# A change to a kernel

A Trainium2 kernel in raw Bass. Each change is traced through the code before it is run; then its result is given, and at the end why.

## The inputs

From the reference program:

~~~python
kernel_name = 'mk_decoder_postln_d1_seqx_r4_be1f2b'
~~~

The reference program's inputs, by name, type and shape:

~~~text
x: float32 [16, 128, 256]
ctx_1024: float32 [16, 128, 256]
L0_attn_Wq: float32 [256, 256]
L0_attn_bq: float32 [256]
L0_attn_Wk: float32 [256, 256]
L0_attn_bk: float32 [256]
L0_attn_Wv: float32 [256, 256]
L0_attn_bv: float32 [256]
L0_attn_Wo: float32 [256, 256]
L0_attn_bo: float32 [256]
L0_attn_ln_g: float32 [256]
L0_attn_ln_b: float32 [256]
L0_xattn_Wq: float32 [256, 256]
L0_xattn_bq: float32 [256]
L0_xattn_Wk: float32 [256, 256]
L0_xattn_bk: float32 [256]
L0_xattn_Wv: float32 [256, 256]
L0_xattn_bv: float32 [256]
L0_xattn_Wo: float32 [256, 256]
L0_xattn_bo: float32 [256]
L0_ffn_wg1: float32 [256, 64]
L0_ffn_bg1: float32 [64]
L0_ffn_wg2: float32 [64, 8]
L0_ffn_w_in: float32 [8, 256, 512]
L0_ffn_w_out: float32 [8, 512, 256]
~~~

## The kernel

This version passes the check below. Parts that the changes do not touch are left out, as marked.

~~~python
from contextlib import ExitStack
import numpy as np
import concourse.bass as bass
from concourse import mybir
f32 = mybir.dt.float32
f16 = mybir.dt.float16
bf16 = mybir.dt.bfloat16
ACT = mybir.ActivationFunctionType
ALU = mybir.AluOpType
AX = mybir.AxisListType
NB, S, D = 16, 128, 256
NH, DH = 16, 16
NE, HID, G = 8, 512, 64
P = 128
# ... lines 15 to 20 stand in the diff
CQV, CK, CO, CQ2, CK2, CV2, CO2 = 0, 512, 768, 1024, 1280, 1536, 1792
NPW = 2048
RQV, RO, RV2, RO2, NROW = 0, 512, 768, 1024, 1280
VK, VK2, VQ2, VG, VB, NVEC = 0, 2, 4, 6, 8, 10
def decoder_layer(nc, x, ctx, wpack, rows, vecs, wg1, bg1, wg2, w_in, w_out, out):
    es = ExitStack()
    with es:
        def sb(name, shape, dt=f32):
            return es.enter_context(nc.sbuf_tensor(name, shape, dt))
        def pair(name, shape, dt=f32):
            return [sb(f"{name}{i}", shape, dt) for i in range(2)]
        def sem(name):
            return es.enter_context(nc.semaphore(name))
# ... lines 34 to 47 stand in the diff
        wl = sb("wl", [P, KC, NPW], f16)
        X = pair("X", [P, D])
        C = pair("C", [P, D])
        XTh = pair("XTh", [P, KC, P], f16)
        XTl = pair("XTl", [P, KC, P], f16)
        QV = pair("QV", [P, 2 * D])
        qmax = pair("qmax", [P, NH])
        QS = pair("QS", [P, D])
        QE = pair("QE", [P, D])
        kmax = pair("kmax", [P, KC])
        knb = pair("knb", [P, KC])
# ... lines 59 to 61 left out
        QKT = pair("QKT", [P, 2 * KC, P])
        ST = pair("ST", [P, KC, P + 8])
        qrec = pair("qrec", [P, NH])
        ON = pair("ON", [P, D])
        OL = pair("OL", [P, D])
        OTh = pair("OTh", [P, KC, P], f16)
        OTl = pair("OTl", [P, KC, P], f16)
        XB = pair("XB", [P, D])
        bst = [pair(f"bst{n}_", [P, 6]) for n in range(3)]
        mv = [pair(f"mv{n}_", [P, 2]) for n in range(3)]
        nmu = [pair(f"nmu{n}_", [P, 1]) for n in range(3)]
        veps = [pair(f"veps{n}_", [P, 1]) for n in range(3)]
        rstd = [pair(f"rstd{n}_", [P, 1]) for n in range(3)]
        CTh = pair("CTh", [P, KC, P], f16)
        CTl = pair("CTl", [P, KC, P], f16)
        R1 = pair("R1", [P, D])
        X1 = pair("X1", [P, D])
# ... lines 79 to 90 stand in the diff
        EXl = pair("EXl", [P, 4, 4, P], f16)
        r2 = pair("r2", [P, NH])
        O2 = pair("O2", [P, D])
        O2Th = pair("O2Th", [P, KC, P], f16)
        O2Tl = pair("O2Tl", [P, KC, P], f16)
        R2 = pair("R2", [P, D])
        X2 = pair("X2", [P, D])
        X2all = sb("X2all", [P, NB, D])
        X2Th = sb("X2Th", [P, KC, NB * P], f16)
        X2Tl = sb("X2Tl", [P, KC, NB * P], f16)
# ... lines 101 to 107 left out
        wg1_f = sb("wg1_f", [P, KC, G])
        wg1h = sb("wg1h", [P, KC, G], f16)
        wg1l = sb("wg1l", [P, KC, G], f16)
        bg1_c = sb("bg1_c", [G, 1])
        wg2_f = sb("wg2_f", [G, NE])
        GG = sb("GG", [G, NB * P])
        L = sb("L", [P, NB, NE])
        lmax = sb("lmax", [P, NB])
        LE = sb("LE", [P, NB, NE])
        lsum = sb("lsum", [P, NB])
        lrec = sb("lrec", [P, NB])
        PR = sb("PR", [P, NB, NE])
        lower = sb("lower", [P, NE, NE])
        gates = sb("gates", [P, NB, NE])
        gates_v = gates[:].rearrange("p b (i q) -> p b i q", q=2)
        rank = sb("rank", [P, NB, NE])
        scratch = stage[:, :, :].rearrange("p k n -> p (k n)")
# ... lines 125 to 127 left out
        EWH = pair("EWH", [P, 2048], f16)
        EWL = pair("EWL", [P, 2048], f16)
        HF = scratch[:, 2048:4096].rearrange("p (h t) -> p h t", h=HC)
        HH = [t[:].rearrange("p u j t -> p u (j t)") for t in EXh]
        HL = [t[:].rearrange("p u j t -> p u (j t)") for t in EXl]
        fst = sb("fst", [P, NB, 6])
        fmv = sb("fmv", [P, NB, 2])
        fnm = sb("fnm", [P, NB])
        fve = sb("fve", [P, NB])
        frs = sb("frs", [P, NB])
        bank = [es.enter_context(nc.psum_tensor(f"bank{i}", [P, 512], f32)) for i in range(8)]
        def chunks(t, n, w=P):
            return t[:, 0:n * w].rearrange("p (c w) -> p c w", c=n)
        s_w_ld = [sem(f"s_w_ld{q}") for q in range(4)]
        s_rows_ld, s_vec_ld, s_g_ld = sem("s_rows_ld"), sem("s_vec_ld"), sem("s_g_ld")
        s_cst, s_cstb = sem("s_cst"), sem("s_cstb")
        s_prep = sem("s_prep")
        s_lnb, s_bo_ps = sem("s_lnb"), sem("s_bo_ps")
        s_bo_fold, s_wo_fold = sem("s_bo_fold"), sem("s_wo_fold")
        s_wsp_h, s_wsp_l = sem("s_wsp_h"), sem("s_wsp_l")
        s_xld = [sem(f"s_xld{p}") for p in range(2)]
        s_cld = [sem(f"s_cld{p}") for p in range(2)]
        s_xT, s_xTh, s_xTl, s_xb = sem("s_xT"), sem("s_xTh"), sem("s_xTl"), sem("s_xb")
        s_qv_ps, s_k_ps, s_qv_sb, s_qmax = sem("s_qv_ps"), sem("s_k_ps"), sem("s_qv_sb"), sem("s_qmax")
        s_km, s_knb, s_ke, s_qs = sem("s_km"), sem("s_knb"), sem("s_ke"), sem("s_qs")
        s_qe, s_krec, s_qk_ps, s_qkT = sem("s_qe"), sem("s_krec"), sem("s_qk_ps"), sem("s_qkT")
        s_st_ps, s_st, s_o_ps, s_qrec = sem("s_st_ps"), sem("s_st"), sem("s_o_ps"), sem("s_qrec")
        s_on, s_ln0, s_onT, s_onTh = sem("s_on"), sem("s_ln0"), sem("s_onT"), sem("s_onTh")
        s_onTl = sem("s_onTl")
        s_bs = [sem(f"s_bs{n}") for n in range(3)]
        s_mv = [sem(f"s_mv{n}") for n in range(3)]
        s_nm = [sem(f"s_nm{n}") for n in range(3)]
        s_ve = [sem(f"s_ve{n}") for n in range(3)]
# ... lines 161 to 168 stand in the diff
        s_o2, s_o2T, s_o2Th, s_o2Tl = sem("s_o2"), sem("s_o2T"), sem("s_o2Th"), sem("s_o2Tl")
        s_ao2, s_r2x, s_x2, s_x2T = sem("s_ao2"), sem("s_r2x"), sem("s_x2"), sem("s_x2T")
        s_x2Th, s_x2Tl = sem("s_x2Th"), sem("s_x2Tl")
        s_x2st = [sem(f"s_x2st{p}") for p in range(2)]
        s_g_ps, s_gg, s_l_ps, s_lsb = sem("s_g_ps"), sem("s_gg"), sem("s_l_ps"), sem("s_lsb")
        s_ewld = [sem(f"s_ewld{q}") for q in range(2)]
        s_ewh, s_ewl, s_up, s_hf = sem("s_ewh"), sem("s_ewl"), sem("s_up"), sem("s_hf")
        s_hh, s_hl, s_dn, s_acc = sem("s_hh"), sem("s_hl"), sem("s_dn"), sem("s_acc")
        s_fbs, s_fmv, s_fve, s_frs = sem("s_fbs"), sem("s_fmv"), sem("s_fve"), sem("s_frs")
        s_fy, s_outs = sem("s_fy"), sem("s_outs")
        def past(row, back):
            return not isinstance(row, int) or row >= back
        def split3(pe, dst, a_h, a_l, b_h, b_l, n=KC):
            for c in range(n):
                for i, (a, b) in enumerate(((a_h, b_h), (a_h, b_l), (a_l, b_h))):
                    last = pe.matmul(dst, a(c), b(c), start=(c == 0 and i == 0), stop=(c == n - 1 and i == 2))
            return last
        def pipeline(eng, order, emit, lag):
            def iteration(half, odd, live):
                for stream, step in order:
                    if stream in live:
                        at = odd - lag[stream]
                        emit(stream, step, 2 * half + at, at % 2, half + at // 2)
            def peeled(i):
                iteration(i // 2, i % 2, [st for st, back in lag.items() if 0 <= i - back < NB])
            for i in range(6):
                peeled(i)
            with eng.Fori(3, NB // 2) as half:
                for odd in range(2):
                    iteration(half, odd, list(lag))
            for i in range(NB, NB + 3):
                peeled(i)
        LAG = {"A": 0, "B": 1, "K": 1, "Q": 1, "V": 1, "C": 2, "D": 3}
        def steps(text):
            return [(word[0], word[1:]) for word in text.split()]
        block = es.enter_context(nc.Block())
        @block.sync
        def _(sp):
            sp.dma_start(vec[:], vecs).then_inc(s_vec_ld, 16)
            for q in range(4):
                sp.dma_start(stage[:, :, 512 * q:512 * q + 512], wpack[:, :, 512 * q:512 * q + 512])\
                  .then_inc(s_w_ld[q], 16)
                if q == 0:
                    sp.dma_start(rowb[:], rows.partition_broadcast(P)).then_inc(s_rows_ld, 16)
# ... lines 213 to 215 left out
            def emit(stream, step, b, p, half):
                if stream == "A":
# ... lines 218 to 221 left out
                    sp.dma_start(X[p][:], x_v[half, p]).then_inc(s_xld[p], 16)
# ... lines 223 to 228 left out
            pipeline(sp, steps("A D"), emit, LAG)
# ... lines 230 to 245 left out
        def _(pool):
            pool.memset(ident[:], 0.0).then_inc(s_cst, 1)
            pool.memset(identb[:], 0.0).then_inc(s_cst, 1)
            pool.memset(blockmask[:], 1.0).then_inc(s_cst, 1)
            pool.memset(pick[:], 0.0).then_inc(s_cst, 1)
            pool.memset(lower[:], 1.0).then_inc(s_cst, 1)
            pool.memset(neghalf[:], -0.5).then_inc(s_cst, 1)
            for p in range(2):
                pool.memset(NM[p][:], 0.0).then_inc(s_cst, 1)
                pool.memset(V2[p][:], 1.0).then_inc(s_cst, 1)
            pool.wait_ge(s_cst, 10)
            for t in (ident, identb):
                pool.affine_select(out=t[:], in_=t[:], compare_op=ALU.not_equal, fill=1.0, base=0,
                                   pattern=[[-1, P]], channel_multiplier=1).then_inc(s_cstb, 1)
            bm = blockmask[:].rearrange("p (g d) -> p g d", g=8)
            pool.affine_select(out=bm, in_=bm, compare_op=ALU.is_ge, fill=0.0, base=0,
                               pattern=[[-DH, 8], [0, DH]], channel_multiplier=1).then_inc(s_cstb, 1)
# ... lines 263 to 278 stand in the diff
            def emit(stream, step, b, p, half):
                if (stream, step) == ("A", "0"):
                    pool.wait_ge(s_bo_fold, 1)
                    pool.wait_ge(s_xld[p], 8 * b + 16 - 8 * p)
                    if past(b, 2):
                        pool.wait_ge(s_r1, b - 1)
                    pool.tensor_tensor(XB[p][:], X[p][:], rowb[:, RO:RO + D], ALU.add).then_inc(s_xb, 1)
                if (stream, step) == ("A", "1"):
# ... lines 287 to 289 left out
                    pool.tensor_tensor(QS[p][:].rearrange("p (h d) -> p h d", h=NH),
                                       QV[p][:, 0:D].rearrange("p (h d) -> p h d", h=NH),
                                       qmax[p][:].unsqueeze(2).to_broadcast([P, NH, DH]),
                                       ALU.subtract).then_inc(s_qs, 1)
# ... lines 294 to 297 left out
                if (stream, step) == ("B", "0"):
# ... lines 299 to 302 left out
                    norm(1, p, b, R1[p][:], X1[p][:], s_x1)
# ... lines 304 to 306 left out
                    pool.tensor_tensor(X1B[p][:], X1[p][:], rowb[:, RO2:RO2 + D], ALU.add).then_inc(s_x1b, 1)
                if stream == "C":
                    u = "abcd".index(step[1])
                    pool.wait_ge(s_exh, 4 * b + u + 1)
                    if past(b, 2):
                        pool.wait_ge(s_pv, 4 * b - 7 + u)
                    pool.tensor_tensor(EXl[p][:, u, :, :], EX[u % 2][:], EXh[p][:, u, :, :], ALU.subtract)\
                        .then_inc(s_exl, 1)
                if (stream, step) == ("D", "3"):
# ... lines 316 to 319 left out
                    norm(2, p, b, R2[p][:], X2[p][:], s_x2)
            pipeline(pool, steps("A0 C0a A1 C0b B0 D3 C0c C0d A4"), emit, LAG)
            for g in range(NB // GT):
                pool.wait_ge(s_fve, g + 1)
                pool.tensor_tensor(frs[:, GT * g:GT * g + GT], fve[:, GT * g:GT * g + GT],
                                   neghalf[:, 0:GT], ALU.pow).then_inc(s_frs, 1)
        @block.scalar
        def _(act):
            for q in range(4):
                act.wait_ge(s_w_ld[q], 16)
# ... lines 330 to 336 stand in the diff
                if (stream, step) == ("A", "0"):
                    act.wait_ge(s_xT, b + 1)
                    if past(b, 2):
                        act.wait_ge(s_k_ps, b - 1)
                    copy(XTh[p][:], chunks(bank[0], KC), s_xTh)
                if (stream, step) == ("A", "1"):
                    act.wait_ge(s_knb, b + 1)
                    if past(b, 2):
# ... lines 345 to 351 stand in the diff
                if (stream, step) == ("A", "2"):
                    act.wait_ge(s_qk_ps, b + 1)
                    if past(b, 2):
                        act.wait_ge(s_o_ps, b - 1)
                    copy(QKT[p][:], chunks(bank[1], 2 * KC), s_qkT)
                if (stream, step) == ("A", "5"):
                    act.wait_ge(s_onT, b + 1)
                    if past(b, 2):
                        act.wait_ge(s_ao_ps, b - 1)
                    copy(OTh[p][:], chunks(bank[0], KC), s_onTh)
                if (stream, step) == ("B", "0"):
                    act.wait_ge(s_cT, b + 1)
                    if past(b, 2):
                        act.wait_ge(s_v2_ps, b - 1)
                    copy(CTh[p][:], chunks(bank[3], KC), s_cTh)
                if (stream, step) == ("B", "1"):
                    act.wait_ge(s_x1T, b + 1)
                    if past(b, 2):
                        act.wait_ge(s_q2_ps, b - 1)
                    copy(X1Th[p][:], chunks(bank[2], KC), s_x1Th)
                if (stream, step) == ("B", "4"):
                    act.wait_ge(s_mT_ps, b + 1)
                    if past(b, 2):
                        act.wait_ge(s_sc, 4 * b - 4)
                    copy(MT[p][:], bank[2][:, 0:P // 2].bitcast(bf16), s_mT)
                if stream == "C":
                    u = "abcd".index(step[1])
# ... lines 379 to 402 stand in the diff
                        act.wait_ge(s_pv, 4 * b - 4)
                    copy(V2h[p][:], V2[p][:], s_v2h)
                if (stream, step) == ("D", "2"):
                    act.wait_ge(s_o2T, b + 1)
                    if past(b, 2):
                        act.wait_ge(s_ao2, b - 1)
                    copy(O2Th[p][:], chunks(bank[7], KC), s_o2Th)
# ... lines 410 to 416 stand in the diff
                               bias=bg1_c[:], scale=1.0 / WSCALE).then_inc(s_gg, 1)
            act.wait_ge(s_lsb, 2)
            act.activation(LE[:], L[:], ACT.Exp).then_inc(s_lsb, 1)
            def weights_high(e, q, part):
                act.wait_ge(s_ewld[q], 16 * e + 32 - 16 * q)
                if not (isinstance(e, int) and e < 2):
                    act.wait_ge(s_dn, 16 * (e - 1))
                for i in range(2):
                    lo = 1024 * i + 256 * part
                    act.activation(EWH[q][:, lo:lo + 256], EWF[q][:, lo:lo + 256], ACT.Copy,
                                   scale=WSCALE).then_inc(s_ewh, 1)
            for part in range(4):
                weights_high(0, 0, part)
            def expert(e, q, g, nxt):
                n = 4 * e + g
                for h in range(HC):
# ... lines 433 to 435 left out
                    act.activation(HF[:, h, :], bank[h][:, :], ACT.Gelu, scale=1.0 / WSCALE).then_inc(s_hf, 1)
# ... lines 437 to 446 left out
                for g in range(4):
                    expert(NE - 2 + q, q, g, q == 0)
        @block.vector
        def _(dve):
            chain = [0]
            def small(op):
# ... lines 453 to 469 stand in the diff
            def weights_low(q):
# ... lines 471 to 477 stand in the diff
            dve.wait_ge(s_rows_ld, 16)
            dve.tensor_tensor(rowb[:, RO:RO + D], bank[0][:, 0:D], rowb[:, RO:RO + D], ALU.add)\
               .then_inc(s_bo_fold, 1)
            for c in range(KC):
                dve.tensor_scalar(stage[:, c, CO:CO + D], stage[:, c, CO:CO + D], vec[:, VG + c:VG + c + 1],
                                  None, ALU.mult).then_inc(s_wo_fold, 1)
# ... lines 484 to 486 left out
            small(dve.tensor_scalar(wg1h[:], wg1_f[:], WSCALE, None, ALU.mult))
            dve.scalar_tensor_tensor(wg1l[:], wg1_f[:], WSCALE, wg1h[:], ALU.mult, ALU.subtract)\
               .then_inc(s_wsp_l, 1)
            def low(dst, src, high, high_done, signal, row):
                dve.wait_ge(high_done, row + 1)
                dve.tensor_tensor(dst, src, high, ALU.subtract).then_inc(signal, 1)
# ... lines 493 to 499 stand in the diff
                if past(b, 2):
                    dve.wait_ge((s_ln0, s_x1, s_x2)[n], b - 1)
                dve.tensor_scalar(veps[n][p][:], mv[n][p][:, 1:2], EPS, None, ALU.add).then_inc(s_ve[n], 1)
                dve.tensor_scalar(nmu[n][p][:], mv[n][p][:, 0:1], -1.0, None, ALU.mult).then_inc(s_nm[n], 1)
            def emit(stream, step, b, p, half):
                if (stream, step) == ("A", "0"):
                    low(XTl[p][:], chunks(bank[0], KC), XTh[p][:], s_xTh, s_xTl, b)
                if (stream, step) == ("A", "1"):
                    dve.wait_ge(s_qv_ps, b + 1)
                    if past(b, 2):
# ... lines 510 to 521 stand in the diff
                        dve.wait_ge(s_ke, 2 * b - 2)
                    dve.tensor_tensor(knb[p][:], vec[:, VK:VK + KC], kmax[p][:], ALU.subtract).then_inc(s_knb, 1)
                    dve.wait_ge(s_qv_sb, b + 1)
                    dve.tensor_reduce(qmax[p][:], QV[p][:, 0:D].rearrange("p (h d) -> p h d", h=NH), AX.X,
                                      ALU.max).then_inc(s_qmax, 1)
                if (stream, step) == ("A", "3"):
                    dve.wait_ge(s_ke, 2 * b + 2)
# ... lines 529 to 533 left out
                    for c in range(KC):
                        dve.scalar_tensor_tensor(ST[p][:, c, 0:P], bank[0][:, c * P:(c + 1) * P],
                                                 krec[p][:, c:c + 1], blockmask[:], ALU.mult, ALU.mult)\
                           .then_inc(s_st, 1)
                if (stream, step) == ("A", "4"):
                    dve.wait_ge(s_o_ps, b + 1)
                    o = chunks(bank[1], KC, P + 8)
# ... lines 541 to 545 left out
                    for c in range(KC):
                        dve.tensor_tensor(ON[p][:, c * P:(c + 1) * P].rearrange("p (h d) -> p h d", d=DH),
                                          o[:, c, 0:P].rearrange("p (h d) -> p h d", d=DH),
                                          qrec[p][:, 8 * c:8 * c + 8].unsqueeze(2).to_broadcast([P, 8, DH]),
                                          ALU.mult).then_inc(s_on, 1)
                    stats(0, p, b, ON[p][:], s_on, 2)
                if (stream, step) == ("A", "5"):
                    low(OTl[p][:], chunks(bank[0], KC), OTh[p][:], s_onTh, s_onTl, b)
                if (stream, step) == ("B", "0"):
                    low(CTl[p][:], chunks(bank[3], KC), CTh[p][:], s_cTh, s_cTl, b)
                if (stream, step) == ("B", "0r"):
                    dve.wait_ge(s_ao_ps, b + 1)
# ... lines 558 to 564 stand in the diff
                    low(X1Tl[p][:], chunks(bank[2], KC), X1Th[p][:], s_x1Th, s_x1Tl, b)
                if (stream, step) == ("V", "2"):
                    dve.wait_ge(s_v2_ps, b + 1)
# ... lines 568 to 575 stand in the diff
                        dve.wait_ge(s_pv, 4 * b - 4)
                    dve.tensor_tensor(V2l[p][:], V2[p][:], V2h[p][:], ALU.subtract).then_inc(s_v2l, 1)
                if (stream, step) == ("B", "3"):
                    if past(b, 2):
# ... lines 580 to 586 stand in the diff
                    pv = chunks(bank[4], NH, DH + 1)
                    dve.reciprocal(r2[p][:], pv[:, :, DH]).then_inc(s_r2, 1)
                    dve.wait_ge(s_r2, b + 1)
                    if past(b, 2):
                        dve.wait_ge(s_o2T, b - 1)
                    dve.tensor_tensor(O2[p][:].rearrange("p (h d) -> p h d", h=NH), pv[:, :, 0:DH],
                                      r2[p][:].unsqueeze(2).to_broadcast([P, NH, DH]), ALU.mult).then_inc(s_o2, 1)
                if (stream, step) == ("D", "2"):
                    low(O2Tl[p][:], chunks(bank[7], KC), O2Th[p][:], s_o2Th, s_o2Tl, b)
                if (stream, step) == ("D", "3"):
                    dve.wait_ge(s_ao2, b + 1)
# ... lines 598 to 609 stand in the diff
            dve.wait_ge(s_lsb, 1)
            dve.tensor_tensor(L[:], logits, lmax[:].unsqueeze(2).to_broadcast([P, NB, NE]), ALU.subtract)\
               .then_inc(s_lsb, 1)
            dve.wait_ge(s_lsb, 3)
            small(dve.tensor_reduce(lsum[:], LE[:], AX.X, ALU.add))
            small(dve.reciprocal(lrec[:], lsum[:]))
            small(dve.tensor_tensor(PR[:], LE[:], lrec[:].unsqueeze(2).to_broadcast([P, NB, NE]), ALU.mult))
            mine = PR[:].unsqueeze(3).to_broadcast([P, NB, NE, NE])
            for b in range(NB):
                small(dve.tensor_copy(CMQ[:, b, :, :], PR[:, b, :].unsqueeze(1).to_broadcast([P, NE, NE])))
            small(dve.tensor_tensor(CMP, CMQ, mine, ALU.is_equal))
            for b in range(NB):
                small(dve.tensor_tensor(CMP[:, b, :, :], CMP[:, b, :, :], lower[:], ALU.mult))
            small(dve.tensor_tensor(CMQ, CMQ, mine, ALU.is_gt))
            small(dve.tensor_tensor(CMP, CMP, CMQ, ALU.add))
            small(dve.tensor_reduce(rank[:], CMP, AX.X, ALU.add))
            small(dve.tensor_scalar(rank[:], rank[:], 1.5, 1.0 / WSCALE, ALU.is_lt, ALU.mult))
            small(dve.tensor_tensor(gates[:], PR[:], rank[:], ALU.mult))
            for p in range(2):
                dve.wait_ge(s_x2st[p], 8 * NB)
            def weights_low_e(e, q, part):
                if not (isinstance(e, int) and e < 2):
                    dve.wait_ge(s_dn, 16 * (e - 1))
                for i in range(2):
                    dve.wait_ge(s_ewh, 8 * e + 2 * part + i + 1)
                    lo = 1024 * i + 256 * part
                    dve.scalar_tensor_tensor(EWL[q][:, lo:lo + 256], EWF[q][:, lo:lo + 256], WSCALE,
                                             EWH[q][:, lo:lo + 256], ALU.mult, ALU.subtract).then_inc(s_ewl, 1)
            for part in range(4):
                weights_low_e(0, 0, part)
            def split_hidden(e, q, g, n, first):
                for h in range(HC):
# ... lines 642 to 646 left out
                    dve.tensor_tensor(HL[n_par(g)][:, h, :], HF[:, h, :], HH[n_par(g)][:, h, :], ALU.subtract)\
# ... lines 648 to 650 left out
            def accumulate(i, q, g, n):
                for t in range(GT):
# ... lines 653 to 656 left out
                    dve.scalar_tensor_tensor(X2all[:, b, :], bank[4 + t][:, 0:D], gates_v[:, b, i, q:q + 1],
                                             X2all[:, b, :], ALU.mult, ALU.add).then_inc(s_acc, 1)
# ... lines 659 to 681 left out
            for g in range(NB // GT):
# ... lines 683 to 690 left out
                dve.wait_ge(s_fmv, GT * (g + 1))
                dve.tensor_scalar(fve[:, GT * g:GT * g + GT], fmv[:, GT * g:GT * g + GT, 1], EPS, None, ALU.add)\
                   .then_inc(s_fve, 1)
            for b in range(NB):
                if b % GT == 0:
                    dve.wait_ge(s_frs, b // GT + 1)
                dve.tensor_scalar(X2all[:, b, :], X2all[:, b, :], fmv[:, b, 0:1], frs[:, b:b + 1],
# ... lines 698 to 704 stand in the diff
                last = pe.matmul(bank[0][:, 0:D], lnb_rep[:, c, :], stage[:, c, CO:CO + D],
                                 start=(c == 0), stop=(c == KC - 1))
            last.then_inc(s_bo_ps, 1)
            pe.wait_ge(s_wsp_l, 4 * KC + 1)
            def w(t, col, width):
                return lambda c: t[:, c, col:col + width]
            def feature_major(dst, col, th, tl, signal):
                for f in range(KC):
                    last = split3(pe, dst[:, f * P:(f + 1) * P],
                                  w(wh, col + f * P, P), w(wl, col + f * P, P),
                                  lambda c: th[:, c, :], lambda c: tl[:, c, :])
                last.then_inc(signal, 1)
            def token_major(dst, col, width, th, tl, signal):
                split3(pe, dst, lambda c: th[:, c, :], lambda c: tl[:, c, :],
                       w(wh, col, width), w(wl, col, width)).then_inc(signal, 1)
            def turn(dst, src, n, signal):
                for c in range(n):
                    last = pe.transpose(dst[:, c * P:(c + 1) * P], src(c), ident[:])
                last.then_inc(signal, 1)
            def emit(stream, step, b, p, half):
                if (stream, step) == ("A", "0"):
# ... lines 726 to 728 left out
                    turn(bank[0], lambda c: X[p][:, c * P:(c + 1) * P], KC, s_xT)
# ... lines 730 to 744 left out
                if (stream, step) == ("A", "3"):
                    pe.wait_ge(s_qkT, b + 1)
                    for c in range(KC):
                        last = pe.matmul(bank[0][:, c * P:(c + 1) * P], QKT[p][:, KC + c, :],
                                         QV[p][:, D + c * P:D + (c + 1) * P], start=True, stop=True)
                    last.then_inc(s_st_ps, 1)
                if (stream, step) == ("A", "4"):
                    pe.wait_ge(s_st, 2 * b + 2)
                    o = chunks(bank[1], KC, P + 8)
                    for c in range(KC):
                        last = pe.matmul(o[:, c, :], QKT[p][:, c, :], ST[p][:, c, :], start=True, stop=True)
                    last.then_inc(s_o_ps, 1)
# ... lines 757 to 764 left out
                if (stream, step) == ("B", "0c"):
                    pe.wait_ge(s_cld[p], 8 * b + 16 - 8 * p)
                    if past(b, 1):
                        pe.wait_ge(s_v2, b)
                    turn(bank[3], lambda c: C[p][:, c * P:(c + 1) * P], KC, s_cT)
                if (stream, step) == ("B", "1k"):
                    pe.wait_ge(s_cTl, b + 1)
                    feature_major(bank[3], CK2, CTh[p], CTl[p], s_k2_ps)
                if (stream, step) == ("B", "1x"):
# ... lines 774 to 817 stand in the diff
                    if past(b, 1):
                        pe.wait_ge(s_o2, b)
# ... lines 820 to 826 stand in the diff
                    last.then_inc(s_pv, 1)
                if (stream, step) == ("D", "2"):
                    pe.wait_ge(s_o2, b + 1)
                    if past(b, 1):
                        pe.wait_ge(s_x2Tl, b)
                    turn(bank[7], lambda c: O2[p][:, c * P:(c + 1) * P], KC, s_o2T)
                if (stream, step) == ("D", "3"):
# ... lines 834 to 838 left out
            pipeline(pe, steps("D2 C0a A0 B0c B0 C0b A1q D3 A1k C1a B1k C0c B1x A2 C1b B2v C0d A3 B2q D4 C1c A4 "
                              "B3a B3b B3c B3d C1d A5 B4"), emit, LAG)
            pe.wait_ge(s_x2Tl, NB)
            pe.wait_ge(s_o2, NB)
            for g in range(4):
                cols = slice(512 * g, 512 * g + 512)
                split3(pe, bank[g][0:G, :], lambda c: wg1h[:, c, :], lambda c: wg1l[:, c, :],
                       lambda c: X2Th[:, c, cols], lambda c: X2Tl[:, c, cols]).then_inc(s_g_ps, 1)
            for b in range(NB):
                if b % 4 == 0:
                    pe.wait_ge(s_gg, b // 4 + 1)
                last = pe.matmul(bank[4][:, b * NE:(b + 1) * NE], GG[:, b * P:(b + 1) * P], wg2_f[:],
                                 start=True, stop=True)
            last.then_inc(s_l_ps, 1)
            def up(e, q, g, n):
                pe.wait_ge(s_ewl, 8 * (e + 1))
                cols = slice(GW * g, GW * g + GW)
                wi_h = EWH[q][:, 0:1024].rearrange("p (k h) -> p k h", k=KC)
                wi_l = EWL[q][:, 0:1024].rearrange("p (k h) -> p k h", k=KC)
                for h in range(HC):
                    if not isinstance(n, int) or n > 0:
                        pe.wait_ge(s_hf, 4 * (n - 1) + h + 1)
                    split3(pe, bank[h][:, :],
                           lambda c: wi_h[:, c, h * P:(h + 1) * P], lambda c: wi_l[:, c, h * P:(h + 1) * P],
                           lambda c: X2Th[:, c, cols], lambda c: X2Tl[:, c, cols]).then_inc(s_up, 1)
# ... lines 864 to 922 left out
~~~

## The check

Each version is built for the chip and then run in the instruction-level simulator with its race detector on. The run must end, and the outputs must be finite and agree with the reference within bounds. A version can fail by a data race, a semaphore race, a deadlock, NaN or inf, wrong values, a read of memory that it has not written, or a refusal by the build. The simulator fills memory that was never written with NaN and refuses most reads of bytes that still belong to an earlier tile.

## Change 1, to the kernel above

~~~diff
--- before.py
+++ after.py
@@ -15,6 +15,7 @@
 KC = D // P
 HC = HID // P
 WSCALE = 256.0
+PSCALE = 64.0
 EPS = 1e-5
 GT = 4
 GW = GT * P
@@ -34,14 +35,13 @@
         ident = sb("ident", [P, P])
         identb = sb("identb", [P, P], bf16)
         blockmask = sb("blockmask", [P, P])
-        evenodd = sb("evenodd", [P, 2])
-        evenodd_s = sb("evenodd_s", [P, 2])
-        pick = sb("pick", [P, 4, P], bf16)
+        mask4 = sb("mask4", [P, 4])
+        pick = sb("pick", [P, 8, P], bf16)
         neghalf = sb("neghalf", [P, NB])
         rowb = sb("rowb", [P, NROW])
         vec = sb("vec", [P, NVEC])
         bq2s = sb("bq2s", [P, KC])
-        bk2m = sb("bk2m", [P, 2, KC])
+        bk2s = sb("bk2s", [P, KC])
         lnb_rep = sb("lnb_rep", [P, KC, P])
         stage = sb("stage", [P, KC, NPW])
         wh = sb("wh", [P, KC, NPW], f16)
@@ -79,12 +79,16 @@
         X1B = pair("X1B", [P, D])
         X1Th = pair("X1Th", [P, KC, P], f16)
         X1Tl = pair("X1Tl", [P, KC, P], f16)
-        K2 = pair("K2", [P, KC, 2, P])
-        Q2 = pair("Q2", [P, KC, P])
+        K2h = pair("K2h", [P, KC, P], f16)
+        K2l = pair("K2l", [P, KC, P], f16)
+        Q2h = pair("Q2h", [P, KC, P], f16)
+        Q2l = pair("Q2l", [P, KC, P], f16)
+        QMh = pair("QMh", [P, KC, 4, P], f16)
+        QMl = pair("QMl", [P, KC, 4, P], f16)
         V2 = pair("V2", [P, NH, DH + 1])
         V2h = pair("V2h", [P, NH, DH + 1], f16)
         V2l = pair("V2l", [P, NH, DH + 1], f16)
-        NM = pair("NM", [P, 4, 32], bf16)
+        NM = pair("NM", [P, 2, 64], bf16)
         MT = pair("MT", [P, P], bf16)
         EX = pair("EX", [P, 4, P])
         EXh = pair("EXh", [P, 4, 4, P], f16)
@@ -161,8 +165,9 @@
         s_rs = [sem(f"s_rs{n}") for n in range(3)]
         s_ao_ps, s_r1, s_x1, s_x1b = sem("s_ao_ps"), sem("s_r1"), sem("s_x1"), sem("s_x1b")
         s_cT, s_cTh, s_cTl, s_x1T = sem("s_cT"), sem("s_cTh"), sem("s_cTl"), sem("s_x1T")
-        s_x1Th, s_x1Tl, s_k2_ps, s_k2 = sem("s_x1Th"), sem("s_x1Tl"), sem("s_k2_ps"), sem("s_k2")
-        s_q2_ps, s_q2, s_v2_ps, s_v2 = sem("s_q2_ps"), sem("s_q2"), sem("s_v2_ps"), sem("s_v2")
+        s_x1Th, s_x1Tl, s_k2_ps, s_k2h = sem("s_x1Th"), sem("s_x1Tl"), sem("s_k2_ps"), sem("s_k2h")
+        s_q2_ps, s_q2h, s_v2_ps, s_v2 = sem("s_q2_ps"), sem("s_q2h"), sem("s_v2_ps"), sem("s_v2")
+        s_k2l, s_q2l, s_qmh, s_qml = sem("s_k2l"), sem("s_q2l"), sem("s_qmh"), sem("s_qml")
         s_nat, s_mx, s_mT_ps, s_mT = sem("s_nat"), sem("s_mx"), sem("s_mT_ps"), sem("s_mT")
         s_sc, s_ex, s_exh, s_exl = sem("s_sc"), sem("s_ex"), sem("s_exh"), sem("s_exl")
         s_v2h, s_v2l, s_pv, s_r2 = sem("s_v2h"), sem("s_v2l"), sem("s_pv"), sem("s_r2")
@@ -263,16 +268,16 @@
             pool.wait_ge(s_cstb, 3)
             pool.affine_select(out=bm, in_=bm, compare_op=ALU.is_ge, fill=0.0, base=DH - 1,
                                pattern=[[DH, 8], [0, DH]], channel_multiplier=-1).then_inc(s_cstb, 1)
-            for q in range(4):
-                pool.affine_select(out=pick[:], in_=pick[:], compare_op=ALU.not_equal, fill=1.0, base=-32 * q,
-                                   pattern=[[-1, 4], [0, P]], channel_multiplier=1).then_inc(s_cstb, 1)
+            for q in range(2):
+                pool.affine_select(out=pick[:], in_=pick[:], compare_op=ALU.not_equal, fill=1.0, base=-64 * q,
+                                   pattern=[[-1, 8], [0, P]], channel_multiplier=1).then_inc(s_cstb, 1)
                 pool.wait_ge(s_cstb, 5 + q)
             pool.affine_select(out=lower[:], in_=lower[:], compare_op=ALU.is_ge, fill=0.0, base=-1,
                                pattern=[[1, NE], [-1, NE]], channel_multiplier=0).then_inc(s_cstb, 1)
             def norm(n, p, b, src, dst, signal):
                 pool.wait_ge(s_ve[n], b + 1)
                 pool.tensor_tensor(rstd[n][p][:], veps[n][p][:], neghalf[:, 0:1], ALU.pow).then_inc(s_rs[n], 1)
-                pool.wait_ge(s_cstb, 9)
+                pool.wait_ge(s_cstb, 7)
                 pool.wait_ge(s_nm[n], b + 1)
                 pool.wait_ge(s_rs[n], b + 1)
                 pool.tensor_scalar(dst, src, nmu[n][p][:], rstd[n][p][:], ALU.add, ALU.mult).then_inc(signal, 1)
@@ -330,7 +335,7 @@
                 if q == 1:
                     act.wait_ge(s_wo_fold, KC)
                 act.activation(wh[:, :, 512 * q:512 * q + 512], stage[:, :, 512 * q:512 * q + 512],
-                               ACT.Copy, scale=WSCALE).then_inc(s_wsp_h, 1)
+                               ACT.Copy, scale=PSCALE).then_inc(s_wsp_h, 1)
             def copy(dst, src, signal):
                 act.activation(dst, src, ACT.Copy).then_inc(signal, 1)
             def emit(stream, step, b, p, half):
@@ -345,7 +350,7 @@
                         act.wait_ge(s_qk_ps, b - 1)
                     for c in range(KC):
                         act.activation(KE[p][:, c, :], bank[0][:, c * P:(c + 1) * P], ACT.Exp,
-                                       bias=knb[p][:, c:c + 1], scale=1.0 / WSCALE,
+                                       bias=knb[p][:, c:c + 1], scale=1.0 / PSCALE,
                                        accum_out=ksum[p][:, c:c + 1]).then_inc(s_ke, 1)
                     act.wait_ge(s_qs, b + 1)
                     act.activation(QE[p][:], QS[p][:], ACT.Exp).then_inc(s_qe, 1)
@@ -379,24 +384,33 @@
                     act.wait_ge(s_sc, 4 * b + u + 1)
                     if past(4 * b + u, 2):
                         act.wait_ge(s_exl, 4 * b + u - 1)
-                    act.activation(EX[u % 2][:], chunks(bank[5 + u % 2], 4), ACT.Exp).then_inc(s_ex, 1)
+                    act.activation(EX[u % 2][:], chunks(bank[5 + u % 2], 4), ACT.Exp, scale=DH ** -0.5 / PSCALE ** 2).then_inc(s_ex, 1)
                     if past(b, 2):
                         act.wait_ge(s_pv, 4 * b - 7 + u)
-                    act.activation(EXh[p][:, u, :, :], chunks(bank[5 + u % 2], 4), ACT.Exp).then_inc(s_exh, 1)
+                    act.activation(EXh[p][:, u, :, :], chunks(bank[5 + u % 2], 4), ACT.Exp, scale=DH ** -0.5 / PSCALE ** 2).then_inc(s_exh, 1)
                 if stream == "K":
                     act.wait_ge(s_k2_ps, b + 1)
                     if past(b, 2):
                         act.wait_ge(s_sc, 4 * b - 4)
                     for c in range(KC):
-                        for par in range(2):
-                            act.activation(K2[p][:, c, par, :], bank[3][:, c * P:(c + 1) * P], ACT.Identity,
-                                           bias=bk2m[:, par, c:c + 1], scale=evenodd_s[:, par:par + 1])\
-                               .then_inc(s_k2, 1)
-                if stream == "Q":
+                        act.activation(K2h[p][:, c, :], bank[3][:, c * P:(c + 1) * P], ACT.Identity,
+                                       bias=bk2s[:, c:c + 1]).then_inc(s_k2h, 1)
+                if (stream, step) == ("Q", "2"):
                     act.wait_ge(s_q2_ps, b + 1)
+                    if past(b, 2):
+                        act.wait_ge(s_qmh, 4 * b - 4)
+                    if past(b, 2):
+                        act.wait_ge(s_q2l, 2 * b - 2)
                     for c in range(KC):
-                        act.activation(Q2[p][:, c, :], bank[2][:, c * P:(c + 1) * P], ACT.Identity,
-                                       bias=bq2s[:, c:c + 1], scale=DH ** -0.5 / WSCALE).then_inc(s_q2, 1)
+                        act.activation(Q2h[p][:, c, :], bank[2][:, c * P:(c + 1) * P], ACT.Identity,
+                                       bias=bq2s[:, c:c + 1]).then_inc(s_q2h, 1)
+                if (stream, step) == ("Q", "m"):
+                    act.wait_ge(s_q2l, 2 * b + 2)
+                    if past(b, 2):
+                        act.wait_ge(s_sc, 4 * b - 4)
+                    for j in range(4):
+                        act.activation(QMl[p][:, :, j, :], Q2l[p][:], ACT.Copy, scale=mask4[:, j:j + 1])\
+                           .then_inc(s_qml, 1)
                 if stream == "V":
                     act.wait_ge(s_v2, b + 1)
                     if past(b, 2):
@@ -410,7 +424,7 @@
                 if (stream, step) == ("D", "4"):
                     act.wait_ge(s_x2T, b + 1)
                     copy(X2Th_v[:, :, half, p, :], chunks(bank[7], KC), s_x2Th)
-            pipeline(act, steps("D2 C0a A0 B0 C0b A1 C0c K2 B1 A2 C0d V2 Q2 D4 A5 B4"), emit, LAG)
+            pipeline(act, steps("D2 C0a A0 B0 C0b A1 C0c K2 B1 A2 C0d V2 Q2 D4 A5 Qm B4"), emit, LAG)
             for g in range(4):
                 act.wait_ge(s_g_ps, g + 1)
                 act.activation(GG[:, 512 * g:512 * g + 512], bank[g][0:G, :], ACT.Gelu,
@@ -453,17 +467,14 @@
                 chain[0] += 1
                 op.then_inc(s_prep, 1)
                 dve.wait_ge(s_prep, chain[0])
-            dve.wait_ge(s_cstb, 9)
-            small(dve.tensor_reduce(evenodd[:, 0:1], blockmask[:, 0:P:2 * DH], AX.X, ALU.add))
-            small(dve.tensor_scalar(evenodd[:, 1:2], evenodd[:, 0:1], -1.0, 1.0, ALU.mult, ALU.add))
-            small(dve.tensor_scalar(evenodd_s[:], evenodd[:], 1.0 / WSCALE, None, ALU.mult))
+            dve.wait_ge(s_cstb, 7)
+            small(dve.tensor_tensor(mask4[:], blockmask[:, 0:P // 2:DH], blockmask[:, P // 2:P:DH], ALU.add))
             for p in range(2):
                 for c in range(KC):
                     small(dve.tensor_copy(ST[p][:, c, P:P + 8], blockmask[:, 0:P:DH]))
             dve.wait_ge(s_vec_ld, 16)
-            small(dve.tensor_scalar(bq2s[:], vec[:, VQ2:VQ2 + KC], DH ** -0.5, None, ALU.mult))
-            for par in range(2):
-                small(dve.tensor_scalar(bk2m[:, par, :], vec[:, VK2:VK2 + KC], evenodd[:, par:par + 1], None, ALU.mult))
+            small(dve.tensor_scalar(bq2s[:], vec[:, VQ2:VQ2 + KC], PSCALE, None, ALU.mult))
+            small(dve.tensor_scalar(bk2s[:], vec[:, VK2:VK2 + KC], PSCALE, None, ALU.mult))
             for c in range(KC):
                 dve.tensor_copy(lnb_rep[:, c, :], vec[:, VB + c:VB + c + 1].to_broadcast([P, P]))\
                    .then_inc(s_lnb, 1)
@@ -471,7 +482,7 @@
                 dve.wait_ge(s_wsp_h, q + 1)
                 cols = slice(512 * q, 512 * q + 512)
                 for c in range(KC):
-                    dve.scalar_tensor_tensor(wl[:, c, cols], stage[:, c, cols], WSCALE, wh[:, c, cols],
+                    dve.scalar_tensor_tensor(wl[:, c, cols], stage[:, c, cols], PSCALE, wh[:, c, cols],
                                              ALU.mult, ALU.subtract).then_inc(s_wsp_l, 1)
             weights_low(0)
             dve.wait_ge(s_bo_ps, 1)
@@ -493,7 +504,7 @@
             def stats(n, p, b, src, ready, parts=1):
                 dve.wait_ge(ready, parts * b + parts)
                 dve.bn_stats(bst[n][p][:], src).then_inc(s_bs[n], 1)
-                dve.wait_ge(s_cstb, 9)
+                dve.wait_ge(s_cstb, 7)
                 dve.wait_ge(s_bs[n], b + 1)
                 dve.bn_aggr(mv[n][p][:], bst[n][p][:]).then_inc(s_mv[n], 1)
                 dve.wait_ge(s_mv[n], b + 1)
@@ -510,12 +521,12 @@
                         dve.wait_ge(s_qs, b - 1)
                     if past(b, 2):
                         dve.wait_ge(s_st_ps, b - 1)
-                    dve.scalar_tensor_tensor(QV[p][:], bank[1][:, :], 1.0 / WSCALE, rowb[:, RQV:RQV + 2 * D],
+                    dve.scalar_tensor_tensor(QV[p][:], bank[1][:, :], 1.0 / PSCALE, rowb[:, RQV:RQV + 2 * D],
                                              ALU.mult, ALU.add).then_inc(s_qv_sb, 1)
                     dve.wait_ge(s_k_ps, b + 1)
                     dve.tensor_reduce(kmax[p][:], chunks(bank[0], KC), AX.X, ALU.max).then_inc(s_km, 1)
                     dve.wait_ge(s_km, 2 * b + 1)
-                    dve.scalar_tensor_tensor(kmax[p][:], kmax[p][:], 1.0 / WSCALE, vec[:, VK:VK + KC],
+                    dve.scalar_tensor_tensor(kmax[p][:], kmax[p][:], 1.0 / PSCALE, vec[:, VK:VK + KC],
                                              ALU.mult, ALU.add).then_inc(s_km, 1)
                     dve.wait_ge(s_km, 2 * b + 2)
                     if past(b, 2):
@@ -558,7 +569,7 @@
                     dve.wait_ge(s_xb, b + 1)
                     if past(b, 2):
                         dve.wait_ge(s_x1, b - 1)
-                    dve.scalar_tensor_tensor(R1[p][:], bank[2][:, 0:D], 1.0 / WSCALE, XB[p][:], ALU.mult, ALU.add)\
+                    dve.scalar_tensor_tensor(R1[p][:], bank[2][:, 0:D], 1.0 / PSCALE, XB[p][:], ALU.mult, ALU.add)\
                        .then_inc(s_r1, 1)
                     stats(1, p, b, R1[p][:], s_r1)
                 if (stream, step) == ("B", "1"):
@@ -568,8 +579,29 @@
                     if past(b, 2):
                         dve.wait_ge(s_v2l, b - 1)
                     dve.scalar_tensor_tensor(V2[p][:, :, 0:DH], bank[3][:, 0:D].rearrange("p (h d) -> p h d", h=NH),
-                                             1.0 / WSCALE, rowb[:, RV2:RV2 + D].rearrange("p (h d) -> p h d", h=NH),
+                                             1.0 / PSCALE, rowb[:, RV2:RV2 + D].rearrange("p (h d) -> p h d", h=NH),
                                              ALU.mult, ALU.add).then_inc(s_v2, 1)
+                if stream == "K":
+                    if past(b, 2):
+                        dve.wait_ge(s_sc, 4 * b - 4)
+                    for c in range(KC):
+                        dve.wait_ge(s_k2h, 2 * b + c + 1)
+                        dve.scalar_tensor_tensor(K2l[p][:, c, :], bank[3][:, c * P:(c + 1) * P], bk2s[:, c:c + 1],
+                                                 K2h[p][:, c, :], ALU.add, ALU.subtract).then_inc(s_k2l, 1)
+                if (stream, step) == ("Q", "m"):
+                    dve.wait_ge(s_q2h, 2 * b + 2)
+                    if past(b, 2):
+                        dve.wait_ge(s_sc, 4 * b - 4)
+                    for j in range(4):
+                        dve.tensor_scalar(QMh[p][:, :, j, :], Q2h[p][:], mask4[:, j:j + 1], None, ALU.mult)\
+                           .then_inc(s_qmh, 1)
+                if (stream, step) == ("Q", "l"):
+                    dve.wait_ge(s_q2h, 2 * b + 2)
+                    if past(b, 2):
+                        dve.wait_ge(s_qml, 4 * b - 4)
+                    for c in range(KC):
+                        dve.scalar_tensor_tensor(Q2l[p][:, c, :], bank[2][:, c * P:(c + 1) * P], bq2s[:, c:c + 1],
+                                                 Q2h[p][:, c, :], ALU.add, ALU.subtract).then_inc(s_q2l, 1)
                 if (stream, step) == ("V", "2l"):
                     dve.wait_ge(s_v2h, b + 1)
                     if past(b, 2):
@@ -580,7 +612,7 @@
                         dve.wait_ge(s_mT_ps, b - 1)
                     for u in range(4):
                         dve.wait_ge(s_nat, 4 * b + u + 1)
-                        dve.tensor_reduce(NM[p][:, u, 0:4], chunks(bank[5 + u % 2], 4), AX.X, ALU.max,
+                        dve.tensor_reduce(NM[p][:, u % 2, 4 * (u // 2):4 * (u // 2) + 4], chunks(bank[5 + u % 2], 4), AX.X, ALU.max,
                                           negate=True).then_inc(s_mx, 1)
                 if (stream, step) == ("C", "1"):
                     dve.wait_ge(s_pv, 4 * b + 4)
@@ -598,12 +630,12 @@
                     dve.wait_ge(s_x1b, b + 1)
                     if past(b, 2):
                         dve.wait_ge(s_x2, b - 1)
-                    dve.scalar_tensor_tensor(R2[p][:], bank[7][:, 0:D], 1.0 / WSCALE, X1B[p][:], ALU.mult, ALU.add)\
+                    dve.scalar_tensor_tensor(R2[p][:], bank[7][:, 0:D], 1.0 / PSCALE, X1B[p][:], ALU.mult, ALU.add)\
                        .then_inc(s_r2x, 1)
                     stats(2, p, b, R2[p][:], s_r2x)
                 if (stream, step) == ("D", "4"):
                     low(X2Tl_v[:, :, half, p, :], chunks(bank[7], KC), X2Th_v[:, :, half, p, :], s_x2Th, s_x2Tl, b)
-            pipeline(dve, steps("D2 A0 B0 B0r A1 D3 B1 A3 V2 D4 V2l A4 B3 C1 A5"), emit, LAG)
+            pipeline(dve, steps("D2 A0 B0 B0r A1 D3 K2 B1 A3 V2 D4 V2l A4 Qm Ql B3 C1 A5"), emit, LAG)
             dve.wait_ge(s_l_ps, 1)
             logits = bank[4][:, 0:NB * NE].rearrange("p (b e) -> p b e", b=NB)
             dve.tensor_reduce(lmax[:], logits, AX.X, ALU.max).then_inc(s_lsb, 1)
@@ -698,7 +730,7 @@
                                   ALU.subtract, ALU.mult).then_inc(s_fy, 1)
         @block.tensor
         def _(pe):
-            pe.wait_ge(s_cstb, 9)
+            pe.wait_ge(s_cstb, 7)
             pe.wait_ge(s_w_ld[1], 16)
             pe.wait_ge(s_lnb, KC)
             for c in range(KC):
@@ -774,44 +806,47 @@
                     pe.wait_ge(s_x1, b + 1)
                     turn(bank[2], lambda c: X1[p][:, c * P:(c + 1) * P], KC, s_x1T)
                 if (stream, step) == ("B", "2v"):
-                    pe.wait_ge(s_k2, 4 * b + 4)
+                    pe.wait_ge(s_k2l, 2 * b + 2)
                     token_major(bank[3][:, 0:D], CV2, D, CTh[p], CTl[p], s_v2_ps)
                 if (stream, step) == ("B", "2q"):
                     pe.wait_ge(s_x1Tl, b + 1)
                     feature_major(bank[2], CQ2, X1Th[p], X1Tl[p], s_q2_ps)
                 if stream == "B" and step[0] == "3":
                     u = "abcd".index(step[1])
-                    rows32 = slice(32 * u, 32 * u + 32)
-                    pe.wait_ge(s_k2, 4 * b + 4)
-                    pe.wait_ge(s_q2, 2 * b + 2)
+                    c, rows64 = u // 2, slice(64 * (u % 2), 64 * (u % 2) + 64)
+                    pe.wait_ge(s_k2h, 2 * b + 2)
+                    pe.wait_ge(s_qmh, 4 * b + 4)
                     if u >= 2:
                         pe.wait_ge(s_mx, 4 * b + u - 1)
                     elif past(b, 1):
                         pe.wait_ge(s_exh, 4 * b + u - 1)
-                    for c in range(KC):
-                        last = pe.matmul(bank[5 + u % 2][:, c * 2 * P:(c + 1) * 2 * P],
-                                         Q2[p][rows32, c, :].bitcast(bf16)[:, 1::2],
-                                         K2[p][rows32, c, :, :].rearrange("p a t -> p (a t)").bitcast(bf16)[:, 1::2],
-                                         start=True, stop=True)
+                    for j in range(4):
+                        last = pe.matmul(bank[5 + u % 2][:, j * P:(j + 1) * P], QMh[p][rows64, c, j, :],
+                                         K2h[p][rows64, c, :], start=True, stop=True)
                     last.then_inc(s_nat, 1)
                 if (stream, step) == ("B", "4"):
+                    pe.wait_ge(s_q2l, 2 * b + 2)
                     pe.wait_ge(s_mx, 4 * b + 4)
-                    pe.transpose(bank[2][:, 0:P // 2].bitcast(bf16), NM[p][:].rearrange("p s j -> p (s j)"),
+                    pe.transpose(bank[2][:, 0:P // 2].bitcast(bf16), NM[p][:].rearrange("p s m -> p (s m)"),
                                  identb[:]).then_inc(s_mT_ps, 1)
                 if stream == "C" and step[0] == "0":
                     u = "abcd".index(step[1])
-                    rows32 = slice(32 * u, 32 * u + 32)
+                    c, rows64 = u // 2, slice(64 * (u % 2), 64 * (u % 2) + 64)
                     pe.wait_ge(s_mT, b + 1)
+                    pe.wait_ge(s_k2l, 2 * b + 2)
+                    pe.wait_ge(s_qml, 4 * b + 4)
                     if u >= 2:
                         pe.wait_ge(s_exh, 4 * b + u - 1)
                     else:
                         pe.wait_ge(s_mx, 4 * b + u + 3)
                     dst = bank[5 + u % 2]
                     for j in range(4):
-                        c, par = j // 2, j % 2
-                        o = dst[:, j * P:(j + 1) * P]
-                        pe.matmul(o, pick[rows32, j, :], MT[p][rows32, :], start=True, stop=False)
-                        last = pe.matmul(o, K2[p][rows32, c, par, :], Q2[p][rows32, c, :], start=False, stop=True)
+                        pe.matmul(dst[:, j * P:(j + 1) * P], pick[rows64, 4 * c + j, :], MT[p][rows64, :],
+                                  start=(j == 0), stop=False)
+                    for k, q in ((K2h, QMh), (K2h, QMl), (K2l, QMh)):
+                        last = pe.matmul(dst[:, :], k[p][rows64, c, :],
+                                         q[p][rows64, c, :, :].rearrange("p j t -> p (j t)"),
+                                         start=False, stop=(k is K2l))
                     last.then_inc(s_sc, 1)
                 if stream == "C" and step[0] == "1":
                     u = "abcd".index(step[1])
@@ -820,7 +855,7 @@
                     pe.wait_ge(s_v2l, b + 1)
                     pe.wait_ge(s_exl, 4 * b + u + 1)
                     for j in range(4):
-                        h = 8 * (j // 2) + 2 * u + j % 2
+                        h = 4 * u + j
                         last = split3(pe, bank[4][:, h * (DH + 1):(h + 1) * (DH + 1)],
                                       lambda c: EXh[p][:, u, j, :], lambda c: EXl[p][:, u, j, :],
                                       lambda c: V2h[p][:, h, :], lambda c: V2l[p][:, h, :], 1)
~~~

### Trace

1. The diff, hunk by hunk.
 - `PSCALE = 64.0` is added.
 - `evenodd`, `evenodd_s` and `bk2m` go; `mask4` and `bk2s` come; `pick` becomes [P,8,P].
 - `K2` and `Q2` become the fp16 pairs `K2h/K2l`, `Q2h/Q2l`, `QMh/QMl`; `NM` is [P,2,64].
 - Semaphores `s_k2h`, `s_k2l`, `s_q2h`, `s_q2l`, `s_qmh` and `s_qml` replace `s_k2` and `s_q2`.
 - Pool: two selects on `pick`; `s_cstb` ends at 7.
 - Act: `PSCALE` in the split, Exp scales, K writes `K2h`, Q2 writes `Q2h`, new Qm writes `QMl`; order changed.
 - Dve: `mask4`, biases, `PSCALE`, new K2, Qm and Ql steps, `NM` index; order changed.
 - PE: 64-row natural scores in banks 5/6, regrouped C0, head index `4 * u + j`, new waits.

2. Does `s_cstb` reach 7? Two identities, two blockmask selects, two picks and `lower` give 2+2+2+1 = 7. The waits `5 + q` are 5 and 6, each met by the pick just issued. All printed waits for 9 become 7. This closes.

3. Do the masks name the right heads? `blockmask[p, 16g+d]` is 1 where p//16 = g. `mask4[p,j]` adds groups j and j+4, so inside either 64-row half exactly head j survives. For u=3: c=1, rows 64..127, j=2 gives feature group 6 of chunk 1, head 14; `4 * u + j` is 14. For u=0, j=0 it is head 0.

4. Does the maximum reach its scores? `NM` column is 64*(u%2) + 4*(u//2) + j. For u=3, j=2 that is 70. `pick` holds 1 at p = 64q + m; with rows 64..127 and m = 4c+j = 6, it selects partition 70. `NM` and `pick` are zero elsewhere from memset.

5. Do the has-written bits work in C0? Pick j=0 has start and clears the bank on all four quadrants, then writes columns 0..127. Picks 1..3 find clear bits and overwrite. The three 512-column matmuls find every bit set and add. One output is 512 fp32, one bank. Even u always uses rows 0..63 and bank 5, odd u rows 64..127 and bank 6, so the two row tiles do not meet in a bank.

6. Are the scales consistent? Q and K each carry 64, biases are multiplied by 64, and Exp uses DH^-0.5/64². R1, R2, V2, QV, kmax and KE all divide by `PSCALE`. The router and expert weights keep `WSCALE`. The rounded maximum is subtracted from all keys of a query, so it cancels. The missing low-low product is tiny.

7. Buffer reuse with depth two: `QMh`, `QMl`, `K2h` and `K2l` wait for `s_sc` 4b-4, which is all four C0 of b-2. For b=2 that is 4. `Q2l` waits `s_qml` 4b-4; `Q2h` waits `s_qmh` 4b-4 and `s_q2l` 2b-2. C0 waits `s_k2l` 2b+2 and `s_qml` 4b+4; its `QMh` and `K2h` were waited for in B3 on the same engine. First reads follow writes.

8. Can the new order deadlock? Dve K2 needs act K2, which needs PE B1k, which needs dve B0, earlier. PE B2v needs dve K2, before B1. Dve Qm needs act Q2 and so PE B2q. PE B3 needs dve Qm, which follows A4, whose PE A4 precedes B3a. Act A5 needs PE A5, after B3d, which needs dve B3, after Ql; Ql needs act Q2, which is before A5, and act Qm of b-2. Act Qm then needs Ql. PE B4 needs Ql and B3. No cycle appears.

9. Space: growth is 12288 - 6144 bytes for the pairs plus 1024 for `pick`, about 7 KiB. The printed tensors come to roughly 188 KiB; lines 101 to 107 are left out, so no exact total exists. Four more semaphores is small.

10. Bank 2 with two readers: act writes `Q2h` for c=0,1, and dve Ql waits `s_q2h` at `2 * b + 2`, so both act reads are complete before dve reads. PE B4 overwrites bank 2 only after `s_q2l` 2b+2. This is ordered.

11. Bank 3 with two readers: act issues `K2h` c=0 then c=1, reading `bank[3][:, c * P:(c + 1) * P]`. Dve waits `s_k2h` at `2 * b + c + 1`. For b=0, c=0 that is 1, met when act's first activation completes. Act's second activation reads columns 128..255 of bank 3 with nothing between it and dve's first read of columns 0..127. Is it held back by anything? Act waits only `s_k2_ps` and `s_sc` before the loop, none inside. So act c=1 and dve c=0 are unordered, on the same bank and all quadrants, and will usually overlap in time.

12. Are disjoint columns and two reads harmless? The Trainium skill's PSUM page says no: a ScalarE read with a VectorE read on one bank and quadrant raises the collision error, even at disjoint columns, and returns wrong data. The byte sets do not conflict, so only a detector that works by bank sees it. The printed parts of the earlier code show no such unordered pair: `low` waits for the whole high copy, and kmax precedes act's Exp through `s_knb`. The passing version thus gives no evidence that such a pair is tolerated.

13. PE against these reads: B2v waits `s_k2l` 2b+2, which follows both `K2h` increments, so PE does not overwrite early.

14. Weighing: masks, scales, bits, reuse and progress close. The remaining fault is the bank 3 read pair in every block, first met at b=0, a PSUM bank conflict. The forecast is a race report, with real doubt over whether two reads are counted. If they are not, nothing else printed stops a pass.

Verdict before the run: it fails with a data race (chance of passing: 50 in 100).

### Result

The version failed with a data race.

~~~text
PsumBankConflict: PSUM bank conflict (core 0): DVE READ(bank3) and the earlier Activation READ(bank3) both use PSUM bank 3, partitions 0-31, and nothing orders them: the earlier instruction is Activation instruction #17 and engine DVE is only synchronized with Activation instructions through #16.
Prior Instruction I-671 : ACT Activation out=[dt.float16@K2h0_set+128:[[256, 128], [1, 128]]] in=[dt.float32@bank3_set+128:[[512, 128], [1, 128]], dt.float32@bk2s_set+1:[[2, 128], [1, 1]], 1, 0] func=ActivationFunctionType.Identity  update:S[s_k2h]++1
Current Instruction I-1893 : DVE TensorScalarPtr wait:S[s_k2h]>=1 out=[dt.float16@K2l0_set:[[256, 128], [1, 128]]] in=[dt.float32@bank3_set:[[512, 128], [1, 128]], dt.float32@bk2s_set:[[2, 128], [1, 1]], dt.float16@K2h0_set:[[256, 128], [1, 128]]] op0=AluOpType.add reverse0=False op1=AluOpType.subtract reverse1=False apply_transpose=False is_tensor_scalar_addr=False is_scalar_tensor_tensor=True is_tensor_tensor_scan=False negate_second_output=False  update:S[s_k2l]++1
~~~

## Trying a fix

Step 11 found it: I-671 is act's K activation for c=1 (`K2h0` offset 128), I-1893 is dve's `K2l0` for c=0, waiting `s_k2h` >= 1, both reading bank 3. Dve must wait for both increments, `2 * b + 2`, before its first read, as `Ql` does with `s_q2h`.

~~~diff
--- before.py
+++ after.py
@@ -586,5 +586,5 @@
                         dve.wait_ge(s_sc, 4 * b - 4)
                     for c in range(KC):
-                        dve.wait_ge(s_k2h, 2 * b + c + 1)
+                        dve.wait_ge(s_k2h, 2 * b + KC)
                         dve.scalar_tensor_tensor(K2l[p][:, c, :], bank[3][:, c * P:(c + 1) * P], bk2s[:, c:c + 1],
                                                  K2h[p][:, c, :], ALU.add, ALU.subtract).then_inc(s_k2l, 1)
~~~

Act raises `s_k2h` twice per block, so 2 * b + 2 means both bank 3 reads of that block are complete before dve's first. Act's K2 waits on nothing from dve's K2 of the same block, so no cycle appears. PE already waits for `s_k2l` before writing bank 3. `Q2h` and `Ql` in bank 2 are ordered by the full count. What remains is a second fault behind this first report, in reuse or numerical bounds; none shows in the printed lines. Chance of passing: 80 in 100.

The patched version passed the check.

The run confirms that waiting for both `s_k2h` increments of the block clears the reported conflict and that the check finds nothing further; the patched version was not run on a chip. The patch cures the fault. VectorE's first `K2l` read now waits for ScalarE's second `K2h` read, which gives up only the overlap that was the fault. The change is otherwise kept whole. The printed code shows no other place to mend.

## Why change 1 failed

The deciding rule comes from the Trainium skill's PSUM page: two engines may not be in one bank and quadrant at once, reads against reads and disjoint columns included. Before the change only ScalarE evacuated the K product from bank 3, and PE waited for `s_k2` at `4 * b + 4`. A chip would be exposed too: that page measures error 1004 and wrong data. Whether these two reads overlap in time was not run.

The trace in hindsight. The forecast of a data race was right. Step 11 decided it, and step 12 supplied the rule for reads at disjoint columns; both hold.

The result settles the doubt in steps 12 and 14 whether two reads are counted. The patched version differs from the failing one only in this wait, and its pass gives no sign in the check of a fault in masks, scales, written bits, reuse or progress. The trace named no second fault.

Step 9's rough total counts printed tensors only, and an exact total could need other left-out lines besides 101 to 107, such as 59 to 61 and 125 to 127. Step 8's PE A5 and step 12's survey of earlier code also stop at the printed parts.

To carry over. When a second engine starts to read a PSUM bank that another engine evacuates in pieces, check that each of its reads is ordered, before or after, against every piece that the other engine reads in the same bank and quadrant, not just against the piece whose data it needs. Disjoint columns and read against read do not excuse the pair.
